# A change to a kernel

A Trainium2 kernel in raw Bass. Each change is traced through the code before it is run; then its result is given, and at the end why.

## The inputs

The reference program's inputs, by name, type and shape:

~~~text
x: float32 [2, 1024, 256]
cond_1024: float32 [2, 256]
L0_cond_weight: float32 [256, 256]
L0_ffn_W_in: float32 [256, 1024]
L0_ffn_b_in: float32 [1024]
L0_ffn_W_out: float32 [1024, 256]
L0_ffn_b_out: float32 [256]
L1_cond_W_f: float32 [256, 256]
L1_cond_b_f: float32 [256]
L1_cond_W_i: float32 [256, 256]
L1_cond_b_i: float32 [256]
L1_cond_W_h: float32 [256, 256]
L1_cond_b_h: float32 [256]
L1_ffn_gate_weight: float32 [8, 256]
L1_ffn_shared_gate_up: float32 [1876, 256]
L1_ffn_shared_down: float32 [256, 938]
L1_ffn_experts_gate_up: float32 [8, 1876, 256]
L1_ffn_experts_down: float32 [8, 256, 938]
~~~

## The kernel

This version passes the check below. Parts that the changes do not touch are left out, as marked.

~~~python
import concourse.bass as bass
from concourse import mybir
from contextlib import ExitStack
F32 = mybir.dt.float32
F16 = mybir.dt.float16
BF16 = mybir.dt.bfloat16
I32 = mybir.dt.int32
U32 = mybir.dt.uint32
ALU = mybir.AluOpType
ACT = mybir.ActivationFunctionType
AX = mybir.AxisListType
ABSMAX = bass.bass_isa.ReduceOp.absmax
P = 128
BATCH, SEQ, D = 2, 1024, 256
TOK = BATCH * SEQ
DC = D // P
FF = 1024
FC = FF // P
E = 8
TOPK = 2
I = 938
IC = -(-I // P)
HALF = I // 2
PAIRS = 2 * DC
DU = IC * D // PAIRS
PAIR = I + DU
SHIFT = PAIR
EW = PAIRS * PAIR
BANK = 512
BLK = 512
NB = TOK // BLK
PAIRS_H = NB * FC // 2
T = TOK // P
JT = TOPK * TOK // P + E
KT = T + JT
RING = 5
ROUTED = (T - 1) // RING
LAST = (KT - 1) // RING
FIRST_LATE = 2
SPLIT_TO = ROUTED + E - FIRST_LATE
assert 1 + ROUTED * RING == T and 1 + LAST * RING == KT
ROW = D + 4
INV, WGT, DST = D, D + 1, D + 2
SLOTS = (JT + 1) * P
OUTR = TOK + P
SHARED_SLOT = E - 1
ROUND = 1.5 * 2.0 ** 23
ROUND256 = ROUND * 256
EPS = 1e-8
TINY = 1e-30
TOP = 2.0 ** 14
STEPS = 4
BESIDE = {10: [(0, 1)], 11: [(0, 2)], 12: [(0, 3)], 13: [(1, 0), (1, 1)], 14: [(1, 2)], 15: [(1, 3)]}
SENDS = {9 + n: range(8 * n, 8 * n + 8) for n in range(4)}
TURN = (6, 7)
LOGITS, CHOOSE, PLACE = 6, 8, 9
LOGIT_BANKS = (2, 1)
def adaln_ffn_moe(nc, x_t, cond_t, cond_w, w_in_t, w_out, bias, rec_w, gate_w, experts, out):
    moved = nc.dram_tensor("moved_rows", (SLOTS, ROW), F32, kind="Internal").ap()
    ctx = ExitStack()
    with ctx:
        def sb(name, shape, dt=F32):
            return ctx.enter_context(nc.sbuf_tensor(name, shape, dt))
        def sem(name):
            return ctx.enter_context(nc.semaphore(name))
        W = sb("weight_slots", [P, SHIFT + E * EW])
        Wh = W[:].bitcast(F16)
        def chunks(ap, c):
            return ap.rearrange("p (c n) -> p c n", c=c)
        def raw(e):
            return e * EW + SHIFT
        NX = DC * TOK
        x0 = chunks(W[:, 0:NX], DC)
        condw = chunks(W[:, NX:NX + DC * D], DC)
        condw_b = W[:, NX + DC * D:NX + 3 * DC * D].rearrange("p (b c n) -> p b c n", b=BATCH, c=DC)
        condw2 = chunks(W[:, NX + 3 * DC * D:NX + 4 * DC * D], DC)
        at = raw(1)
        win_raw = chunks(W[:, at:at + FC * D], FC)
        wout_q = W[:, at:at + FC * D // 2].bitcast(F16).rearrange("p (c n) -> p c n", c=FC)
        at += FC * D
# ... lines 81 to 83 left out
        at = raw(2)
# ... lines 85 to 89 left out
        def hid(b, f):
            g = raw(5) - FC * TOK + (b * FC + f) * BLK
            return W[:, g:g + BLK]
        def hid_pair(m):
            g = raw(5) - FC * TOK + 2 * m * BLK
            return W[:, g:g + 2 * BLK]
        def hid_halves(m):
            g = raw(5) - FC * TOK + 2 * (m - 2) * BLK
            return Wh[:, 2 * g:2 * g + 4 * BLK].rearrange("p (q h n) -> p q h n", q=2, h=2)
        assert raw(5) - FC * TOK - 4 * BLK >= raw(1) + 2 * FC * D
        def gsum(b, c):
            g = at + b * BLK // SEQ * (T // BATCH * ROW) + (b % (SEQ // BLK) * DC + c) * BLK
            return W[:, g:g + BLK]
# ... lines 103 to 106 left out
        rt = chunks(W[:, a5:a5 + 8 * P], 8)
# ... lines 108 to 119 left out
        bia = sb("bia", [P, 16])
# ... lines 121 to 126 left out
        before = sb("before", [P, P], BF16)
# ... lines 128 to 146 left out
        tile_v = sb("tile_v", [1, KT + 1], I32)
# ... lines 148 to 153 left out
        winv = sb("winv", [P, 2, E + 1])
        xin = sb("xin", [P, RING, ROW])
        gup_inv = sb("gup_inv", [P, KT + 1])
        out_wgt = sb("out_wgt", [P, KT + 1])
        y_scale = sb("y_scale", [P, KT])
        dst = sb("dst", [P, KT + 1], I32)
        xT = sb("xT", [P, 2, DC, P], F16)
        work = sb("work", [P, 2 * I])
        silu = work[:, 0:I].rearrange("p (b n) -> p b n", b=2)
        h = work[:, I:2 * I]
        x0_hi = chunks(work[:, 0:DC * BLK], DC)
        x1r = chunks(work[:, 0:4 * D], 4)
        h_inv = sb("h_inv", [P, 3])
        hn = sb("hn", [P, IC * P])
        h_T = sb("h_T", [P, 2, IC, P], F16)
        yb = sb("yb", [P, RING, D])
        idx = sb("idx", [P, RING], U32)
        ps = ctx.enter_context(nc.psum_tensor("ps", [P, 8 * BANK], F32))
        def bank(b, a=0, n=BANK):
            return ps[:, b * BANK + a:b * BANK + a + n]
        def unit_views(slot, p, unit):
            a = slot * EW + (p * PAIR + unit * I)
            n = (I, DU)[unit]
            return W[:, bass.ds(a + SHIFT, n)], Wh[:, bass.ds(a * 2, n)], Wh[:, bass.ds(a * 2 + n, n)]
        ld_cond = sem("ld_cond")
        ld_small = sem("ld_small")
        ld_win = sem("ld_win")
        ld_wout = sem("ld_wout")
        ld_shared = sem("ld_shared")
        consts = sem("consts")
        ident_ok = sem("ident_ok")
        blank_ok = sem("blank_ok")
        blank_out = sem("blank_out")
        dve_step = sem("dve_step")
        pool_step = sem("pool_step")
# ... lines 189 to 234 left out
        logits_kept = sem("logits_kept")
        shifted = sem("shifted")
        exp_done = sem("exp_done")
        chosen_ready = sem("chosen_ready")
        rank_done = sem("rank_done")
# ... lines 240 to 251 left out
        low_done = sem("low_done")
        split_done = sem("split_done")
        xT_raw = sem("xT_raw")
        xT_ready = sem("xT_ready")
        meta_ready = sem("meta_ready")
        g_done = sem("g_done")
        u_done = sem("u_done")
        silu_ready = sem("silu_ready")
        h_ready = sem("h_ready")
        h_step = sem("h_step")
        yscale_ready = sem("yscale_ready")
        hn_ready = sem("hn_ready")
        t_done = sem("t_done")
        hT_high = sem("hT_high")
        hT_low = sem("hT_low")
        d_done = sem("d_done")
        y_ready = sem("y_ready")
        idx_ready = sem("idx_ready")
        add_turn = sem("add_turn")
        added = sem("added")
        ld_x = [sem(f"ld_x{b}") for b in range(NB)]
        stored = [sem(f"stored{u}") for u in range(4)]
        xin_ready = [sem(f"xin_ready{u}") for u in range(RING)]
        ld_exp = [sem(f"ld_exp{e}") for e in range(ROUTED)]
        ld_late = sem("ld_late")
        block = ctx.enter_context(nc.Block())
        @block.sync
        def _(sp):
            sp.dma_start(cond[:], cond_t).then_inc(ld_cond, 16)
            sp.dma_start(condw, cond_w).then_inc(ld_cond, 16)
            for b in range(NB):
                t = slice(b * BLK, (b + 1) * BLK)
                sp.dma_start(x1[:, :, t], x_t[:, :, t]).then_inc(ld_x[b], 16)
            sp.dma_start(win_raw, w_in_t).then_inc(ld_win, 16)
            sp.dma_start(bia[:], bias).then_inc(ld_small, 16)
            sp.dma_start(wout, w_out).then_inc(ld_wout, 16)
            sp.dma_start(recw, rec_w).then_inc(ld_small, 16)
            sp.dma_start(gatew[:], gate_w).then_inc(ld_small, 16)
            sp.dma_start(W[:, raw(SHARED_SLOT):raw(SHARED_SLOT) + EW], experts[E]).then_inc(ld_shared, 16)
            sp.wait_ge(blank_ok, 1)
            sp.dma_start(moved.rearrange("(j p) n -> p j n", p=P),
                         blank.unsqueeze(1).to_broadcast([P, JT + 1, ROW])).then_inc(blank_out, 16)
            def load_expert(e):
                sp.dma_start(W[:, raw(e):raw(e) + EW], experts[e]).then_inc(ld_exp[e], 16)
            sp.wait_ge(xq_ready, NB)
            sp.wait_ge(xs_mm, NB * DC)
            load_expert(0)
            sp.wait_ge(mm2_done, NB * DC)
# ... lines 300 to 303 left out
            def load_x(j, u):
                sp.dma_start(xin[:, u, :], moved[bass.ds(j * P, P), :]).then_inc(xin_ready[u], 16)
            def load_late(e):
                if e > FIRST_LATE:
                    sp.wait_ge(ld_late, 16 * (e - FIRST_LATE))
                sp.dma_start(W[:, raw(e):raw(e) + EW], experts[e]).then_inc(ld_late, 16)
            sp.wait_ge(hid_ready, BATCH * DC)
            load_late(2)
# ... lines 312 to 338 left out
            load_x(JT, 0)
            sp.wait_ge(xin_ready[0], 16 * (JT // RING + 1))
            sp.wait_ge(added, 16 * (KT + 2))
        @block.gpsimd
        def _(pool):
            G = nc.gpsimd
# ... lines 345 to 353 left out
            G.memset(hn[:, I:IC * P], 0.0).then_inc(consts, 1)
            G.memset(tile_v[0:1, 0:T], 0).then_inc(consts, 1)
            G.memset(tile_at[0:1, 0:T], 2 * SHARED_SLOT * EW).then_inc(consts, 1)
            pool.wait_ge(pool_step, 5)
            G.affine_select(out=ident[:], in_=ident[:], compare_op=ALU.not_equal, fill=1.0, base=0,
# ... lines 359 to 364 left out
            G.tensor_copy(iota_f[:], iota_i[:]).then_inc(consts, 1)
            pool.wait_ge(ident_ok, 1)
            G.tensor_copy(ident_h[:], ident[:]).then_inc(consts, 1)
            pool.wait_ge(blank_ok, 1)
            for q in range(2):
                G.dma_start(out[TOK + q * 64:TOK + q * 64 + 64, :], blank[q * 64:q * 64 + 64, 0:D])\
                    .then_inc(added, 16)
            pool.wait_ge(xmax_part, 1)
            G.partition_all_reduce(amax[:, 9:10], amax[:, 8:9], P, ABSMAX).then_inc(xmax_all, 1)
            pool.wait_ge(ld_small, 16 * 3)
            pool.wait_ge(xs_mm, NB * DC)
            for c in range(DC):
                G.tensor_scalar(x1[:, c, :], x1[:, c, :], b_out[:, c:c + 1], 1.0, ALU.add, ALU.mult)\
                    .then_inc(xb_ready, 1)
            pool.wait_ge(wstat_ready, 1)
            pool.wait_ge(wint_done, 2 * DC)
            for f in range(FC):
                G.tensor_scalar(wout[:, f, :], wout[:, f, :], wstat[:, 6, f:f + 1], ROUND, ALU.mult, ALU.add)\
                    .then_inc(wq_step, 1)
            pool.wait_ge(wq_step, FC)
            G.tensor_scalar(wout, wout, ROUND + 127.0, ROUND - 128.0, ALU.min, ALU.max).then_inc(wq_step, 1)
            pool.wait_ge(wq_step, FC + 1)
            G.tensor_scalar(wout_q, wout, -ROUND, 1.0, ALU.add, ALU.mult).then_inc(woutq_ready, 1)
            pool.wait_ge(wtop_part, 1)
            G.partition_all_reduce(wtop[:, 1:2], wtop[:, 0:1], P, ABSMAX).then_inc(wtop_all, 1)
            def full_max(v):
                pool.wait_ge(wmax_part, v + 1)
                pool.sem_inc(max_turn, 1)
                G.partition_all_reduce(all_max[:], own_max[:], P, ABSMAX).then_inc(wmax_all, 1)
# ... lines 394 to 397 left out
            for n in range(NB * FC):
                pool.wait_ge(hclamp, n // 2 + 1)
                G.tensor_scalar(hid(*divmod(n, FC)), hid(*divmod(n, FC)), -ROUND, wsf[:, n % FC:n % FC + 1],
                                ALU.add, ALU.mult).then_inc(hscaled, 1)
            pool.wait_ge(wscale_ready, 1)
# ... lines 403 to 416 left out
            def add(i, u):
                G.tensor_copy(idx[:, u:u + 1].bitcast(I32), dst[:, bass.ds(i, 1)]).then_inc(idx_ready, 1)
                pool.wait_ge(y_ready, i + 1)
                pool.wait_ge(added, (i + 2) * 16)
                pool.wait_ge(idx_ready, i + 1)
                pool.sem_inc(add_turn, 1)
                G.indirect_dma_start(out, bass.IndirectOffsetOnAxis(ap=idx[:, u:u + 1], axis=0), yb[:, u, :],
                                     None, compute_op=ALU.add).then_inc(added, 16)
# ... lines 425 to 454 left out
        def _(act):
            A = nc.scalar.activation
# ... lines 457 to 474 left out
            for b in range(NB):
                t = slice(b * BLK, (b + 1) * BLK)
                A(x0[:, :, t], x0[:, :, t], ACT.Identity, bias=big[:, 0:1], scale=sc[:, 2:3]).then_inc(xround, 1)
            for g in range(NB * FC):
                b, f = divmod(g, FC)
# ... lines 480 to 483 left out
            for m in range(PAIRS_H + 2):
                if m < PAIRS_H:
                    A(hid_pair(m), hid_pair(m), ACT.Identity, bias=big[:, 0:1], scale=sc[:, 4:5]).then_inc(hround, 1)
                if m >= 2:
                    act.wait_ge(hscaled, 2 * (m - 1))
# ... lines 489 to 492 left out
            def gates(n):
                b, c = divmod(n, DC)
                t = slice(b * BLK, (b + 1) * BLK)
                act.wait_ge(rec_done, n + 1)
                a = 3 * (n % 2)
                A(fgate[:, c, t], bank(a), ACT.Sigmoid, bias=b_rec[:, 0, c:c + 1])
                A(igate[:, c, t], bank(a + 1), ACT.Sigmoid, bias=b_rec[:, 1, c:c + 1])
                A(cand[:, c, t], bank(a + 2), ACT.Identity, bias=b_rec[:, 2, c:c + 1]).then_inc(gates_done, 1)
            for n in range(NB * DC):
                gates(n)
# ... lines 503 to 507 left out
            def drain_rows(t0):
                for t in range(t0, t0 + 4):
                    act.wait_ge(rowt_done, t0 + 4)
                    if t >= 4:
                        act.wait_ge(rows_ready, t - 3)
                    A(hrow[:, t % 4, :], bank(t // 2 % 2, t % 2 * D, D), ACT.Copy).then_inc(rows_raw, 1)
            drain_rows(0)
            drain_rows(4)
            gate_ps = ps[:, 0:2 * BANK].rearrange("p (b n) -> p b n", b=2)[:, :, 0:HALF]
            def silu_of(k, first=False):
                act.wait_ge(g_done, k + 1)
                act.wait_ge(meta_ready, k + 1)
                if not first:
                    act.wait_ge(h_ready, k)
                A(silu, gate_ps, ACT.Silu, scale=gup_inv[:, bass.ds(k, 1)]).then_inc(silu_ready, 1)
            def drain_y(i, u):
                act.wait_ge(d_done, i + 1)
                act.wait_ge(yscale_ready, i + 1)
                A(yb[:, u, :], bank(6, 0, D), ACT.Copy, scale=y_scale[:, bass.ds(i, 1)]).then_inc(y_ready, 1)
            def drain_x(k):
                act.wait_ge(xT_raw, k + 1)
                A(xT[:].rearrange("p s c t -> p (s c t)"), bank(7, 0, D).bitcast(F16), ACT.Copy).then_inc(xT_ready, 1)
            def high_h(k):
                act.wait_ge(t_done, k + 1)
                A(h_T[:, 0].rearrange("p c t -> p (c t)"), ps[:, 4 * BANK:6 * BANK], ACT.Copy).then_inc(hT_high, 1)
            def norm_h(k):
                act.wait_ge(h_step, k * 3 + 3)
                A(hn[:, 0:I], h, ACT.Copy, scale=h_inv[:, 2:3]).then_inc(hn_ready, 1)
            def high_halves(e, step):
                v = e + 1
                act.wait_ge(wscale_ready, v + 1)
                for p in range(2 * step - 4, 2 * step - 2):
                    for unit in range(2):
                        src, hi, _ = unit_views(e, p, unit)
                        act.wait_ge(low_done, v * (2 * PAIRS) + (2 * p + unit + 1))
                        A(hi, src, ACT.Copy, scale=wscale[:, unit:unit + 1]).then_inc(high_done, 1)
            drain_x(0)
            for u in range(4):
                act.wait_ge(stored[u], 16 * T // 4)
            for k in range(T):
                silu_of(k, k == 0)
                if k in TURN:
                    drain_rows(T // 2 + 4 * TURN.index(k))
                drain_x(k + 1)
                if k >= 2:
                    if k >= 2 + RING:
                        act.wait_ge(added, (k + 1 - RING) * 16 + 16)
                    drain_y(k - 2, (k - 2) % RING)
                if k >= 1:
                    high_h(k - 1)
                if k == 0:
                    act.wait_ge(consts, 11)
                norm_h(k)
                if k == CHOOSE:
                    act.wait_ge(shifted, 1)
                    A(rt[:, 1, :], rt[:, 0, :], ACT.Exp).then_inc(exp_done, 1)
                for e, step in BESIDE.get(k, ()):
                    if step >= 2:
                        high_halves(e, step)
            for steps, splits in (((ROUTED, SPLIT_TO), True), ((SPLIT_TO, LAST), False)):
                with act.Fori(*steps) as q:
                    for u in range(RING):
                        k = q * RING + (u + 1)
                        silu_of(k)
                        drain_x(q * RING + (u + 2))
                        act.wait_ge(added, (q * RING + (u + 3 - RING)) * 16)
                        drain_y(q * RING + (u - 1), (u - 1) % RING)
                        high_h(q * RING + u)
                        norm_h(k)
                        if splits and u in (2, 3):
                            high_halves(q - (ROUTED - FIRST_LATE), u)
            act.wait_ge(added, 16 * (KT - RING + 1))
            drain_y(KT - 2, (KT - 2) % RING)
            high_h(KT - 1)
            act.wait_ge(added, 16 * (KT - RING + 2))
            drain_y(KT - 1, (KT - 1) % RING)
        @block.vector
        def _(dve):
            steps = [0]
            def then(ins):
                steps[0] += 1
                ins.then_inc(dve_step, 1)
                dve.wait_ge(dve_step, steps[0])
            V = nc.vector
# ... lines 592 to 601 left out
            def weight_scale(w, a):
                then(V.tensor_reduce(wstat[:, a, :], w, AX.X, ALU.max, apply_absolute_value=True))
                then(V.tensor_scalar(wstat[:, a, :], wstat[:, a, :], EPS, None, ALU.max))
                then(V.reciprocal(wstat[:, a + 1, :], wstat[:, a, :]))
                V.tensor_scalar(wstat[:, a + 2, :], wstat[:, a + 1, :], 127.0, None, ALU.mult)
                return V.tensor_scalar(wstat[:, a + 3, :], wstat[:, a, :], 1.0 / 127.0, None, ALU.mult)
# ... lines 608 to 616 left out
            for b in range(NB):
                for c in range(DC):
# ... lines 619 to 622 left out
                    if n == 2:
                        dve.wait_ge(ld_wout, 16)
                        weight_scale(wout, 4).then_inc(wstat_ready, 1)
                        dve.wait_ge(wstat_ready, 1)
                        V.tensor_reduce(wtop[:, 0:1], wstat[:, 7, :], AX.X, ALU.max).then_inc(wtop_part, 1)
            then(ins)
            V.tensor_reduce(amax[:, 8:9], amax[:, 0:8], AX.X, ALU.max).then_inc(xmax_part, 1)
            dve.wait_ge(xmax_all, 1)
            then(V.tensor_scalar(sc[:, 0:1], amax[:, 9:10], EPS, None, ALU.max))
# ... lines 632 to 635 left out
            for b in range(NB):
                t = slice(b * BLK, (b + 1) * BLK)
                dve.wait_ge(xround, b + 1)
                then(V.tensor_scalar(x0[:, :, t], x0[:, :, t], ROUND - 32768.0, ROUND + 32767.0, ALU.max, ALU.min))
                then(V.tensor_scalar(x0_hi, x0[:, :, t], ROUND, ROUND256, ALU.subtract, ALU.add))
                then(V.tensor_scalar(xq[:, 0, :, t], x0_hi, ROUND256, None, ALU.subtract))
                V.scalar_tensor_tensor(xq[:, 1, :, t], x0[:, :, t], ROUND, xq[:, 0, :, t], ALU.subtract,
                                       ALU.subtract).then_inc(xq_ready, 1)
            def maxima(slot, half):
                pairs = W[:, bass.ds(raw(slot) + half * 2 * PAIR, 2 * PAIR)].rearrange("p (q n) -> p q n", q=2)
                V.tensor_reduce(part_max[:, 0, half:half + 1], pairs[:, :, 0:I], AX.XY, ALU.max,
                                apply_absolute_value=True)
                V.tensor_reduce(part_max[:, 1, half:half + 1], pairs[:, :, I:PAIR], AX.XY, ALU.max,
                                apply_absolute_value=True).then_inc(max_step, 1)
            def own_maximum(v):
                dve.wait_ge(max_step, v * 2 + 2)
                V.tensor_reduce(own_max[:], part_max[:], AX.X, ALU.max).then_inc(wmax_part, 1)
            def weight_scales(v):
                dve.wait_ge(wmax_all, v + 1)
                col = bass.ds(v, 1)
                V.tensor_scalar(winv[:, :, col], all_max[:].unsqueeze(2), TINY, 1.0 / TOP, ALU.max, ALU.mult)
                V.tensor_scalar(winv_now[:], all_max[:], TINY, 1.0 / TOP, ALU.max, ALU.mult).then_inc(winv_ready, 1)
                dve.wait_ge(winv_ready, v + 1)
                V.reciprocal(wscale[:], winv_now[:]).then_inc(wscale_ready, 1)
                dve.wait_ge(wscale_ready, v + 1)
            for n in range(NB * FC):
                b, f = divmod(n, FC)
                dve.wait_ge(gelu_done, n + 1)
                if n in (20, 26):
                    dve.wait_ge(ld_shared, 16)
                    maxima(SHARED_SLOT, int(n == 26))
                if n == 27:
                    own_maximum(0)
                if n == 30:
                    weight_scales(0)
                ins = V.tensor_reduce(amax[:, 10 + n:11 + n], hid(b, f), AX.X, ALU.max,
                                      apply_absolute_value=True)
            then(ins)
            V.tensor_reduce(amax[:, 42:43], amax[:, 10:42], AX.X, ALU.max).then_inc(hmax_part, 1)
            dve.wait_ge(hmax_all, 1)
            then(V.tensor_scalar(sc[:, 5:6], amax[:, 43:44], EPS, None, ALU.max))
            then(V.reciprocal(sc[:, 6:7], sc[:, 5:6]))
            V.tensor_scalar(sc[:, 7:8], sc[:, 5:6], 1.0 / 32767.0, None, ALU.mult)
# ... lines 679 to 684 left out
            def split_hidden(m):
                if m < PAIRS_H:
                    dve.wait_ge(hround, m + 1)
                    V.tensor_scalar(hid_pair(m), hid_pair(m), ROUND + 32767.0, ROUND - 32768.0, ALU.min, ALU.max)\
                        .then_inc(hclamp, 1)
                if m >= 2:
                    dve.wait_ge(hhigh, m - 1)
                    halves = hid_halves(m - 2)
                    V.tensor_tensor(halves[:, :, 1, :], hid_pair(m - 2).rearrange("p (q n) -> p q n", q=2),
                                    halves[:, :, 0, :], ALU.subtract).then_inc(hq_ready, 1)
            def drain_x1(b):
                dve.wait_ge(xb_ready, DC)
                for c in range(DC):
                    g = DC * b + c
                    t = slice(b * BLK, (b + 1) * BLK)
                    dve.wait_ge(mm2_done, g + 1)
                    V.scalar_tensor_tensor(x1[:, c, t], bank(g), wtop[:, 3:4], x1[:, c, t], ALU.mult, ALU.add)\
                        .then_inc(x1_ready, 1)
            def low_halves(slot, v, pairs):
                for p in pairs:
                    for unit in range(2):
                        src, hi, lo = unit_views(slot, p, unit)
                        dve.wait_ge(high_done, v * (2 * PAIRS) + (2 * p + unit + 1))
                        V.scalar_tensor_tensor(lo, src, wscale[:, unit:unit + 1], hi, ALU.mult, ALU.subtract)\
                            .then_inc(low_done, 1)
                if p == PAIRS - 1:
                    dve.wait_ge(low_done, v * (2 * PAIRS) + (2 * PAIRS + 2))
                    dve.sem_inc(split_done, 1)
            def weight_step(e, step):
                if step < 2:
                    maxima(e, step)
                    if step == 1:
                        own_maximum(e + 1)
                else:
                    low_halves(e, e + 1, range(2 * step - 4, 2 * step - 2))
# ... lines 720 to 728 left out
            def gate_sum(b, c):
                t = slice(b * BLK, (b + 1) * BLK)
                n = DC * b + c + 1
                dve.wait_ge(gates_done, n)
                then(V.scalar_tensor_tensor(gsum(b, c), fgate[:, c, t], EPS, igate[:, c, t], ALU.add, ALU.add))
                V.reciprocal(gsum(b, c), gsum(b, c)).then_inc(inv_ready, 1)
            def recur(bb, c):
                t = slice(bb * SEQ, (bb + 1) * SEQ)
                dve.wait_ge(decay_ready, DC * (bb + 1) * (SEQ // BLK))
                f = fgate[:, c, t]
                V.tensor_tensor_scan(hT[:, c, t], f, f, cond[:, c, bb:bb + 1], ALU.mult, ALU.bypass)
                dve.wait_ge(info_ready, DC * (bb + 1) * (SEQ // BLK))
                suffix = cand[:, c, t]
                then(V.tensor_tensor_scan(suffix[:, ::-1], f[:, ::-1], f[:, ::-1], 1.0, ALU.mult, ALU.bypass))
                i = igate[:, c, t]
                then(V.tensor_tensor(i, i, suffix, ALU.mult))
                then(V.tensor_tensor_scan(suffix, i, i, 0.0, ALU.add, ALU.bypass))
                V.tensor_tensor(hT[:, c, t], hT[:, c, t], suffix, ALU.add).then_inc(hid_ready, 1)
# ... lines 747 to 763 left out
            def keep_logits(half):
                dve.wait_ge(logits_done, half + 1)
                V.tensor_copy(rt[:, 7, half * P // 2:(half + 1) * P // 2], bank(LOGIT_BANKS[half], 0, P // 2)).then_inc(logits_kept, 1)
                dve.wait_ge(logits_kept, half + 1)
            def take_shared_meta(k):
                dve.wait_ge(rows_ready, k + 1)
                V.tensor_tensor(gup_inv[:, k:k + 1], rows[:, k, INV:INV + 1], winv[:, 0, 0:1], ALU.mult)
                V.tensor_copy(out_wgt[:, k:k + 1], winv[:, 1, 0:1])
                V.tensor_copy(dst[:, k:k + 1], rowid[:, k:k + 1]).then_inc(meta_ready, 1)
# ... lines 773 to 785 left out
            def te(i):
                return rt[:, i, :].rearrange("p (t e) -> p t e", e=E)
            def per_tile(i):
                return r1[:, i, :].unsqueeze(2).to_broadcast([P, T, E])
            def choose():
                logits = te(7)
                then(V.tensor_reduce(r1[:, 0, :], logits, AX.X, ALU.max))
                V.tensor_tensor(te(0), logits, per_tile(0), ALU.subtract).then_inc(shifted, 1)
                dve.wait_ge(exp_done, 1)
                then(V.tensor_reduce(r1[:, 1, :], te(1), AX.X, ALU.add))
                then(V.reciprocal(r1[:, 2, :], r1[:, 1, :]))
# ... lines 797 to 815 left out
            def keep_ranks():
                dve.wait_ge(rank_done, 1)
                V.tensor_copy(te(7), bank(0, 0, P).rearrange("p (t e) -> p t e", e=E))
                V.tensor_copy(rt[:, 5, :].rearrange("p (e t) -> p e t", e=E),
                              bank(0, P, P).rearrange("p (t e) -> p e t", e=E)).then_inc(ranks_kept, 1)
                dve.wait_ge(ranks_kept, 1)
            def place():
# ... lines 823 to 827 left out
                then(V.tensor_scalar(r8[:, 1, :], r8[:, 0, :], ROUND, ROUND, ALU.add, ALU.subtract))
                then(V.tensor_scalar(r8[:, 2, :], r8[:, 1, :], 1.0, None, ALU.max))
                then(V.tensor_tensor_scan(r8[:, 3, :], r8[:, 2, :], r8[:, 2, :], 0.0, ALU.add, ALU.bypass))
                then(V.tensor_tensor(r8[:, 4, :], r8[:, 3, :], r8[:, 2, :], ALU.subtract))
                then(V.tensor_scalar(r8[:, 5, :], r8[:, 4, :], float(P), None, ALU.mult))
                then(V.tensor_tensor(rt[:, 5, :], rt[:, 6, :], rt[:, 5, :], ALU.subtract))
                then(V.tensor_tensor(te(7), te(7), et.rearrange("p e t -> p t e"), ALU.add))
                then(V.tensor_tensor(te(7), te(7), r8[:, 5, :].unsqueeze(1).to_broadcast([P, T, E]), ALU.add))
                for k in range(TOPK):
                    then(V.tensor_tensor(te(3 + k), te(3 + k), te(7), ALU.mult))
                    then(V.tensor_reduce(topf[:, k, :], te(3 + k), AX.X, ALU.add))
                V.tensor_copy(slot_of[:], topf[:])
                V.tensor_copy(rows[:, :, WGT:WGT + 1], r1[:, 6, :].unsqueeze(2)).then_inc(route_ready, 1)
                then(V.tensor_tensor(owner_f, r8[0:1, 3, :].unsqueeze(1).to_broadcast([1, JT + 1, E]),
                                     iota_f[0:1, :].unsqueeze(2).to_broadcast([1, JT + 1, E]), ALU.is_le))
                then(V.tensor_reduce(owner_r[:], owner_f, AX.X, ALU.add))
                then(V.tensor_scalar(owner_r[:], owner_r[:], E - 1.0, None, ALU.min))
                V.tensor_scalar(tile_v[0:1, T:KT + 1], owner_r[:], 1.0, None, ALU.add)
                V.tensor_scalar(tile_at[0:1, T:KT + 1], owner_r[:], 2.0 * EW, None, ALU.mult).then_inc(owner_ready, 1)
            up_ps = ps[:, 2 * BANK:4 * BANK].rearrange("p (b n) -> p b n", b=2)[:, :, 0:HALF]
            def times_up(k, first=False):
                dve.wait_ge(u_done, k + 1)
                dve.wait_ge(silu_ready, k + 1)
                if not first:
                    dve.wait_ge(hn_ready, k)
                V.tensor_tensor(h.rearrange("p (b n) -> p b n", b=2), silu, up_ps, ALU.mult).then_inc(h_ready, 1)
                dve.wait_ge(h_ready, k + 1)
                V.tensor_reduce(h_inv[:, 0:1], h, AX.X, ALU.max, apply_absolute_value=True).then_inc(h_step, 1)
                dve.wait_ge(h_step, k * 3 + 1)
                V.tensor_scalar(h_inv[:, 1:2], h_inv[:, 0:1], TINY, 1.0 / TOP, ALU.max, ALU.mult).then_inc(h_step, 1)
                dve.wait_ge(h_step, k * 3 + 2)
                V.reciprocal(h_inv[:, 2:3], h_inv[:, 1:2]).then_inc(h_step, 1)
                one = bass.ds(k, 1)
                V.scalar_tensor_tensor(y_scale[:, one], h_inv[:, 1:2], gup_inv[:, one], out_wgt[:, one], ALU.mult,
                                       ALU.mult).then_inc(yscale_ready, 1)
            def take_meta(k, u, loaded, v):
                dve.wait_ge(*loaded)
                one = bass.ds(k, 1)
                V.tensor_tensor(gup_inv[:, one], xin[:, u, INV:INV + 1], winv[:, 0, bass.ds(v, 1)], ALU.mult)
                V.tensor_tensor(out_wgt[:, one], xin[:, u, WGT:WGT + 1], winv[:, 1, bass.ds(v, 1)], ALU.mult)
                V.tensor_copy(dst[:, one], xin[:, u, DST:DST + 1].bitcast(I32)).then_inc(meta_ready, 1)
            def low_h(k):
                dve.wait_ge(hT_high, k + 1)
                V.tensor_tensor(h_T[:, 1].rearrange("p c t -> p (c t)"), ps[:, 4 * BANK:6 * BANK],
                                h_T[:, 0].rearrange("p c t -> p (c t)"), ALU.subtract).then_inc(hT_low, 1)
            def scales_of(k):
                return dve.value_load(tile_v[0:1, bass.ds(k, 1)], min_val=0, max_val=E)
            for k in range(T):
                times_up(k, k == 0)
# ... lines 877 to 880 left out
                else:
                    take_meta(T, 0, (xin_ready[0], 16), scales_of(T))
                if k < 4:
                    gate_sum(2 + k // 2, k % 2)
                elif k < 6:
                    recur(1, k - 4)
                if k in TURN:
                    make_rows(T // 2 + 4 * TURN.index(k))
                if k == CHOOSE:
                    choose()
                beside = BESIDE.get(k, ())
                for e, step in beside:
                    if step < 2:
                        if step == 0:
                            dve.wait_ge(ld_exp[e], 16)
                        weight_step(e, step)
                    if step == 2:
                        weight_scales(e + 1)
                if k >= 1:
                    low_h(k - 1)
                if k == PLACE:
                    keep_ranks()
                    place()
                for e, step in beside:
                    if step >= 2:
                        weight_step(e, step)
            for steps_, splits in (((ROUTED, SPLIT_TO), True), ((SPLIT_TO, LAST), False)):
                with dve.Fori(*steps_) as q:
                    for u in range(RING):
                        k = q * RING + (u + 1)
                        times_up(k)
                        i = q * RING + (u + 2)
                        more, v = divmod(u + 1, RING)
                        take_meta(i, v, (xin_ready[v], (q + (more + 1 - ROUTED)) * 16), scales_of(i))
                        e = q - (ROUTED - FIRST_LATE)
                        if splits and u < 2:
                            if u == 0:
                                dve.wait_ge(ld_late, (q - (ROUTED - 1)) * 16)
                            weight_step(e, u)
                        if splits and u == 2:
                            weight_scales(q + (FIRST_LATE - ROUTED + 1))
                        low_h(q * RING + u)
                        if splits and u in (2, 3):
                            weight_step(e, u)
            low_h(KT - 1)
        @block.tensor
        def _(pe):
            M = nc.tensor.matmul
            pe.wait_ge(condw_ready, BATCH * DC)
            n = 0
            for b in range(NB):
# ... lines 932 to 980 left out
                                    start=(f == 0 and not low), stop=(f == FC - 1 and low == 1))
                        if f == FC - 1:
                            ins.then_inc(mm2_done, 1)
            def turn_rows(t0):
                for t in range(t0, t0 + 4):
                    for c in range(DC):
                        ins = nc.tensor.transpose(bank(t // 2 % 2, (t % 2 * DC + c) * P, P),
                                                  hT[:, c, t * P:(t + 1) * P], ident[:])
                    ins.then_inc(rowt_done, 1)
            pe.wait_ge(ld_small, 16 * 3)
            for n in range(NB * DC):
                if n == NB * DC - 1:
                    pe.wait_ge(gates_done, n)
                    pe.wait_ge(hid_ready, DC)
                    turn_rows(0)
                b, o = divmod(n, DC)
                a = 3 * (n % 2)
                pe.wait_ge(x1_ready, max(DC * (b + 1), a + 3))
                if n >= 2:
                    pe.wait_ge(gates_done, n - 1)
# ... lines 1001 to 1012 left out
            def logits(half):
                for t in range(half * T // 2, (half + 1) * T // 2):
                    for c in range(DC):
                        ins = M(bank(LOGIT_BANKS[half], t % (T // 2) * E, E), hT[:, c, t * P:(t + 1) * P], gatew[:, c, :],
                                start=(c == 0), stop=(c == DC - 1))
                ins.then_inc(logits_done, 1)
# ... lines 1019 to 1021 left out
            pe.wait_ge(gates_done, NB * DC)
            def turn_x(row, loaded):
                pe.wait_ge(*loaded)
                halves = row[:, 0:D].bitcast(F16)
                to = bank(7, 0, D).bitcast(F16)
                for q in range(2 * DC):
                    ins = nc.tensor.transpose(to[:, q * P:(q + 1) * P], halves[:, q * P:(q + 1) * P], ident_h[:])
                ins.then_inc(xT_raw, 1)
            def product(which, at):
                for c in range(DC):
                    a = 2 * PAIR * (2 * c + which)
                    for part, low in ((0, 0), (0, 1), (1, 0)):
                        for b in range(2):
                            ins = M(bank(2 * which + b, 0, HALF), xT[:, part, c, :],
                                    Wh[:, bass.ds(at + (a + low * I + b * HALF), HALF)],
                                    start=(c == 0 and part == 0 and low == 0), stop=(c == DC - 1 and part == 1))
                return ins
            def gate_up(k, at, first=False):
                pe.wait_ge(xT_ready, k + 1)
                if not first:
                    pe.wait_ge(silu_ready, k)
                product(0, at).then_inc(g_done, 1)
                if not first:
                    pe.wait_ge(h_ready, k)
                product(1, at).then_inc(u_done, 1)
            def down(i, at, first=False):
                pe.wait_ge(hT_low, i + 1)
                if not first:
                    pe.wait_ge(y_ready, i)
                for c in range(IC):
                    a = 2 * (c // 2 * PAIR + I) + c % 2 * D
                    for part, low in ((0, 0), (0, 1), (1, 0)):
                        ins = M(bank(6, 0, D), h_T[:, part, c, :], Wh[:, bass.ds(at + (a + low * DU), D)],
                                start=(c == 0 and part == 0 and low == 0), stop=(c == IC - 1 and part == 1))
                ins.then_inc(d_done, 1)
            def turn_h(i, first=False):
                pe.wait_ge(hn_ready, i + 1)
                if not first:
                    pe.wait_ge(hT_low, i)
                for c in range(IC):
                    ins = nc.tensor.transpose(bank(4, c * P, P), hn[:, c * P:(c + 1) * P], ident[:])
                ins.then_inc(t_done, 1)
            def weights_of(k):
                v = pe.value_load(tile_v[0:1, bass.ds(k, 1)], min_val=0, max_val=E)
                pe.wait_ge(split_done, v + 1)
                return place_of(k)
            def place_of(k):
                return pe.value_load(tile_at[0:1, bass.ds(k, 1)], min_val=0, max_val=2 * SHARED_SLOT * EW)
            shared = 2 * SHARED_SLOT * EW
            pe.wait_ge(consts, 11)
            turn_x(rows[:, 0, :], (rows_ready, 1))
            pe.wait_ge(split_done, 1)
            pe.wait_ge(rows_raw, 8)
            pe.wait_ge(logits_kept, 1)
            for k in range(T):
                if k - 1 in TURN:
                    pe.wait_ge(rows_raw, T // 2 + 4 * (TURN.index(k - 1) + 1))
                if k - 1 == LOGITS:
                    pe.wait_ge(logits_kept, 2)
                if k - 1 == PLACE:
                    pe.wait_ge(ranks_kept, 1)
                gate_up(k, shared, k == 0)
                if k in TURN:
                    pe.wait_ge(silu_ready, k + 1)
                    pe.wait_ge(hid_ready, BATCH * DC)
                    turn_rows(T // 2 + 4 * TURN.index(k))
                if k == LOGITS:
                    pe.wait_ge(rows_raw, 12)
                    logits(1)
                if k + 1 < T:
                    turn_x(rows[:, k + 1, :], (rows_ready, k + 2))
                else:
                    turn_x(xin[:, 0, :], (xin_ready[0], 16))
                if k >= 2:
                    down(k - 2, shared, k == 2)
                if k >= 1:
                    turn_h(k - 1, k == 1)
                if k == PLACE:
                    pe.wait_ge(silu_ready, k + 1)
                    pe.wait_ge(chosen_ready, 1)
                    flat = chosen[:].rearrange("p t e -> p (t e)")
                    M(bank(0, 0, P), before[:], flat, start=True, stop=True)
                    M(bank(0, P, P), ones[:], flat, start=True, stop=True).then_inc(rank_done, 1)
            pe.wait_ge(owner_ready, 1)
            with pe.Fori(ROUTED, LAST) as q:
                for u in range(RING):
                    k = q * RING + (u + 1)
                    gate_up(k, weights_of(k))
                    more, v = divmod(u + 1, RING)
                    turn_x(xin[:, v, :], (xin_ready[v], (q + (more + 1 - ROUTED)) * 16))
                    down(q * RING + (u - 1), place_of(q * RING + (u - 1)))
                    turn_h(q * RING + u)
            down(KT - 2, place_of(KT - 2))
            turn_h(KT - 1)
            down(KT - 1, place_of(KT - 1))
def kernel(**inputs):
    import numpy as np
    import concourse.bacc as bacc
    from concourse.bass_utils import run_bass_kernel_spmd as run
    def part(a, c):
        return np.ascontiguousarray(a.reshape(c, P, -1).transpose(1, 0, 2))
    n = {k: np.asarray(v) for k, v in inputs.items()}
    def expert(gate_up, down):
        gu = part(gate_up.T, DC).reshape(P, PAIRS, I)
        dn = part(np.pad(down.T, ((0, IC * P - I), (0, 0))), IC).reshape(P, PAIRS, DU)
        return np.concatenate([gu, dn], 2).reshape(P, EW)
    all_experts = [expert(n["L1_ffn_experts_gate_up"][e], n["L1_ffn_experts_down"][e]) for e in range(E)]
    all_experts.append(expert(n["L1_ffn_shared_gate_up"], n["L1_ffn_shared_down"]))
    bias = [part(n["L0_ffn_b_in"][:, None], FC)[:, :, 0], part(n["L0_ffn_b_out"][:, None], DC)[:, :, 0]]
    bias += [part(n[f"L1_cond_b_{g}"][:, None], DC)[:, :, 0] for g in "fih"]
    arrays = {
        "x_t": part(n["x"].reshape(TOK, D).T, DC),
# ... lines 1134 to 1136 left out
        "w_out": part(n["L0_ffn_W_out"], FC),
        "bias": np.concatenate(bias, 1),
        "rec_w": np.ascontiguousarray(np.stack([part(n[f"L1_cond_W_{g}"].T, DC) for g in "fih"], 1)),
        "gate_w": part(n["L1_ffn_gate_weight"].T, DC),
# ... lines 1141 to 1143 left out
    args = [nc.dram_tensor(f"in_{k}", a.shape, F32, kind="ExternalInput").ap() for k, a in arrays.items()]
    out = nc.dram_tensor("out_rows", (OUTR, D), F32, kind="ExternalOutput").ap()
# ... lines 1146 to 1149 left out
~~~

## The check

Each version is built for the chip and then run in the instruction-level simulator with its race detector on. The run must end, and the outputs must be finite and agree with the reference within bounds. A version can fail by a data race, a semaphore race, a deadlock, NaN or inf, wrong values, a read of memory that it has not written, or a refusal by the build. The simulator fills memory that was never written with NaN and refuses most reads of bytes that still belong to an earlier tile.

## Change 1, to the kernel above

~~~diff
--- before.py
+++ after.py
@@ -49,6 +49,7 @@
 EPS = 1e-8
 TINY = 1e-30
 TOP = 2.0 ** 14
+TOP_SUM = 2.0 ** 15
 STEPS = 4
 BESIDE = {10: [(0, 1)], 11: [(0, 2)], 12: [(0, 3)], 13: [(1, 0), (1, 1)], 14: [(1, 2)], 15: [(1, 3)]}
 SENDS = {9 + n: range(8 * n, 8 * n + 8) for n in range(4)}
@@ -176,6 +177,7 @@
             n = (I, DU)[unit]
             return W[:, bass.ds(a + SHIFT, n)], Wh[:, bass.ds(a * 2, n)], Wh[:, bass.ds(a * 2 + n, n)]
         ld_cond = sem("ld_cond")
+        ld_bias = sem("ld_bias")
         ld_small = sem("ld_small")
         ld_win = sem("ld_win")
         ld_wout = sem("ld_wout")
@@ -258,6 +260,7 @@
         u_done = sem("u_done")
         silu_ready = sem("silu_ready")
         h_ready = sem("h_ready")
+        h_summed = sem("h_summed")
         h_step = sem("h_step")
         yscale_ready = sem("yscale_ready")
         hn_ready = sem("hn_ready")
@@ -283,11 +286,11 @@
                 t = slice(b * BLK, (b + 1) * BLK)
                 sp.dma_start(x1[:, :, t], x_t[:, :, t]).then_inc(ld_x[b], 16)
             sp.dma_start(win_raw, w_in_t).then_inc(ld_win, 16)
-            sp.dma_start(bia[:], bias).then_inc(ld_small, 16)
+            sp.dma_start(bia[:], bias).then_inc(ld_bias, 16)
             sp.dma_start(wout, w_out).then_inc(ld_wout, 16)
+            sp.dma_start(W[:, raw(SHARED_SLOT):raw(SHARED_SLOT) + EW], experts[E]).then_inc(ld_shared, 16)
             sp.dma_start(recw, rec_w).then_inc(ld_small, 16)
             sp.dma_start(gatew[:], gate_w).then_inc(ld_small, 16)
-            sp.dma_start(W[:, raw(SHARED_SLOT):raw(SHARED_SLOT) + EW], experts[E]).then_inc(ld_shared, 16)
             sp.wait_ge(blank_ok, 1)
             sp.dma_start(moved.rearrange("(j p) n -> p j n", p=P),
                          blank.unsqueeze(1).to_broadcast([P, JT + 1, ROW])).then_inc(blank_out, 16)
@@ -371,7 +374,7 @@
                     .then_inc(added, 16)
             pool.wait_ge(xmax_part, 1)
             G.partition_all_reduce(amax[:, 9:10], amax[:, 8:9], P, ABSMAX).then_inc(xmax_all, 1)
-            pool.wait_ge(ld_small, 16 * 3)
+            pool.wait_ge(ld_bias, 16)
             pool.wait_ge(xs_mm, NB * DC)
             for c in range(DC):
                 G.tensor_scalar(x1[:, c, :], x1[:, c, :], b_out[:, c:c + 1], 1.0, ALU.add, ALU.mult)\
@@ -520,6 +523,9 @@
                 if not first:
                     act.wait_ge(h_ready, k)
                 A(silu, gate_ps, ACT.Silu, scale=gup_inv[:, bass.ds(k, 1)]).then_inc(silu_ready, 1)
+            def sum_h(k):
+                act.wait_ge(h_ready, k + 1)
+                A(work[:, 0:I], h, ACT.Abs, accum_out=h_inv[:, 0:1]).then_inc(h_summed, 1)
             def drain_y(i, u):
                 act.wait_ge(d_done, i + 1)
                 act.wait_ge(yscale_ready, i + 1)
@@ -531,7 +537,7 @@
                 act.wait_ge(t_done, k + 1)
                 A(h_T[:, 0].rearrange("p c t -> p (c t)"), ps[:, 4 * BANK:6 * BANK], ACT.Copy).then_inc(hT_high, 1)
             def norm_h(k):
-                act.wait_ge(h_step, k * 3 + 3)
+                act.wait_ge(h_step, k * 2 + 2)
                 A(hn[:, 0:I], h, ACT.Copy, scale=h_inv[:, 2:3]).then_inc(hn_ready, 1)
             def high_halves(e, step):
                 v = e + 1
@@ -549,6 +555,10 @@
                 if k in TURN:
                     drain_rows(T // 2 + 4 * TURN.index(k))
                 drain_x(k + 1)
+                sum_h(k)
+                if k == CHOOSE:
+                    act.wait_ge(shifted, 1)
+                    A(rt[:, 1, :], rt[:, 0, :], ACT.Exp).then_inc(exp_done, 1)
                 if k >= 2:
                     if k >= 2 + RING:
                         act.wait_ge(added, (k + 1 - RING) * 16 + 16)
@@ -558,9 +568,6 @@
                 if k == 0:
                     act.wait_ge(consts, 11)
                 norm_h(k)
-                if k == CHOOSE:
-                    act.wait_ge(shifted, 1)
-                    A(rt[:, 1, :], rt[:, 0, :], ACT.Exp).then_inc(exp_done, 1)
                 for e, step in BESIDE.get(k, ()):
                     if step >= 2:
                         high_halves(e, step)
@@ -570,6 +577,7 @@
                         k = q * RING + (u + 1)
                         silu_of(k)
                         drain_x(q * RING + (u + 2))
+                        sum_h(k)
                         act.wait_ge(added, (q * RING + (u + 3 - RING)) * 16)
                         drain_y(q * RING + (u - 1), (u - 1) % RING)
                         high_h(q * RING + u)
@@ -661,12 +669,12 @@
             for n in range(NB * FC):
                 b, f = divmod(n, FC)
                 dve.wait_ge(gelu_done, n + 1)
-                if n in (20, 26):
+                if n in (6, 12):
                     dve.wait_ge(ld_shared, 16)
-                    maxima(SHARED_SLOT, int(n == 26))
-                if n == 27:
+                    maxima(SHARED_SLOT, int(n == 12))
+                if n == 13:
                     own_maximum(0)
-                if n == 30:
+                if n == 20:
                     weight_scales(0)
                 ins = V.tensor_reduce(amax[:, 10 + n:11 + n], hid(b, f), AX.X, ALU.max,
                                       apply_absolute_value=True)
@@ -851,11 +859,11 @@
                 if not first:
                     dve.wait_ge(hn_ready, k)
                 V.tensor_tensor(h.rearrange("p (b n) -> p b n", b=2), silu, up_ps, ALU.mult).then_inc(h_ready, 1)
-                dve.wait_ge(h_ready, k + 1)
-                V.tensor_reduce(h_inv[:, 0:1], h, AX.X, ALU.max, apply_absolute_value=True).then_inc(h_step, 1)
-                dve.wait_ge(h_step, k * 3 + 1)
-                V.tensor_scalar(h_inv[:, 1:2], h_inv[:, 0:1], TINY, 1.0 / TOP, ALU.max, ALU.mult).then_inc(h_step, 1)
-                dve.wait_ge(h_step, k * 3 + 2)
+            def h_scales(k):
+                dve.wait_ge(h_summed, k + 1)
+                V.tensor_scalar(h_inv[:, 1:2], h_inv[:, 0:1], TINY, 1.0 / TOP_SUM, ALU.max, ALU.mult)\
+                    .then_inc(h_step, 1)
+                dve.wait_ge(h_step, k * 2 + 1)
                 V.reciprocal(h_inv[:, 2:3], h_inv[:, 1:2]).then_inc(h_step, 1)
                 one = bass.ds(k, 1)
                 V.scalar_tensor_tensor(y_scale[:, one], h_inv[:, 1:2], gup_inv[:, one], out_wgt[:, one], ALU.mult,
@@ -896,6 +904,7 @@
                         weight_step(e, step)
                     if step == 2:
                         weight_scales(e + 1)
+                h_scales(k)
                 if k >= 1:
                     low_h(k - 1)
                 if k == PLACE:
@@ -919,6 +928,7 @@
                             weight_step(e, u)
                         if splits and u == 2:
                             weight_scales(q + (FIRST_LATE - ROUTED + 1))
+                        h_scales(k)
                         low_h(q * RING + u)
                         if splits and u in (2, 3):
                             weight_step(e, u)
@@ -987,7 +997,7 @@
                         ins = nc.tensor.transpose(bank(t // 2 % 2, (t % 2 * DC + c) * P, P),
                                                   hT[:, c, t * P:(t + 1) * P], ident[:])
                     ins.then_inc(rowt_done, 1)
-            pe.wait_ge(ld_small, 16 * 3)
+            pe.wait_ge(ld_small, 16 * 2)
             for n in range(NB * DC):
                 if n == NB * DC - 1:
                     pe.wait_ge(gates_done, n)
@@ -1036,11 +1046,12 @@
                                     Wh[:, bass.ds(at + (a + low * I + b * HALF), HALF)],
                                     start=(c == 0 and part == 0 and low == 0), stop=(c == DC - 1 and part == 1))
                 return ins
-            def gate_up(k, at, first=False):
+            def gate(k, at, first=False):
                 pe.wait_ge(xT_ready, k + 1)
                 if not first:
                     pe.wait_ge(silu_ready, k)
                 product(0, at).then_inc(g_done, 1)
+            def up(k, at, first=False):
                 if not first:
                     pe.wait_ge(h_ready, k)
                 product(1, at).then_inc(u_done, 1)
@@ -1061,10 +1072,8 @@
                 for c in range(IC):
                     ins = nc.tensor.transpose(bank(4, c * P, P), hn[:, c * P:(c + 1) * P], ident[:])
                 ins.then_inc(t_done, 1)
-            def weights_of(k):
-                v = pe.value_load(tile_v[0:1, bass.ds(k, 1)], min_val=0, max_val=E)
-                pe.wait_ge(split_done, v + 1)
-                return place_of(k)
+            def owner_of(k):
+                return pe.value_load(tile_v[0:1, bass.ds(k, 1)], min_val=0, max_val=E)
             def place_of(k):
                 return pe.value_load(tile_at[0:1, bass.ds(k, 1)], min_val=0, max_val=2 * SHARED_SLOT * EW)
             shared = 2 * SHARED_SLOT * EW
@@ -1080,7 +1089,8 @@
                     pe.wait_ge(logits_kept, 2)
                 if k - 1 == PLACE:
                     pe.wait_ge(ranks_kept, 1)
-                gate_up(k, shared, k == 0)
+                gate(k, shared, k == 0)
+                up(k, shared, k == 0)
                 if k in TURN:
                     pe.wait_ge(silu_ready, k + 1)
                     pe.wait_ge(hid_ready, BATCH * DC)
@@ -1106,10 +1116,18 @@
             with pe.Fori(ROUTED, LAST) as q:
                 for u in range(RING):
                     k = q * RING + (u + 1)
-                    gate_up(k, weights_of(k))
-                    more, v = divmod(u + 1, RING)
-                    turn_x(xin[:, v, :], (xin_ready[v], (q + (more + 1 - ROUTED)) * 16))
-                    down(q * RING + (u - 1), place_of(q * RING + (u - 1)))
+                    if u == 0:
+                        v, at = owner_of(k), {0: place_of(k)}
+                    pe.wait_ge(split_done, v + 1)
+                    gate(k, at[u])
+                    if u < 2:
+                        at[u - 2] = place_of(q * RING + (u - 1))
+                    if u < RING - 1:
+                        v, at[u + 1] = owner_of(q * RING + (u + 2)), place_of(q * RING + (u + 2))
+                    up(k, at[u])
+                    more, w = divmod(u + 1, RING)
+                    turn_x(xin[:, w, :], (xin_ready[w], (q + (more + 1 - ROUTED)) * 16))
+                    down(q * RING + (u - 1), at[u - 2])
                     turn_h(q * RING + u)
             down(KT - 2, place_of(KT - 2))
             turn_h(KT - 1)
~~~

### Trace

1. The diff, in order:
   - `TOP_SUM` is a new constant, 2^15. New semaphores are `ld_bias` and `h_summed`.
   - SP: the `bia` load counts on `ld_bias`. The shared-expert load moves ahead of `recw` and `gatew`.
   - Pool waits `ld_bias` 16 instead of `ld_small` 48.
   - ACT: new `sum_h` (reads `h`, writes `work[:, 0:I]` and `h_inv[:, 0:1]`). `norm_h` waits `k * 2 + 2`. The Exp at `CHOOSE` moves up.
   - DVE: the shared maxima move to n = 6 and 12, `own_maximum(0)` to 13, `weight_scales(0)` to 20. The max reduce is removed and `h_scales` now stands before `low_h`.
   - PE: waits `ld_small` 32. `gate_up` splits into `gate` and `up`. Loop values are kept in `v` and `at`.

2. Load counts. `ld_small` now has two producers, 32 in total. The printed PE wait is 32, so it means both loads are complete; Pool's `ld_bias` 16 is one complete load. Other readers of `bia`: `gates` reads `b_rec` after `rec_done`. Has PE still seen the bias arrive? PE waits `x1_ready`; `drain_x1` waits `xb_ready, DC`; Pool raises that after `ld_bias`. Transitively closed. The gelu's reader of the input bias and its wait are left out, so they are not judged.

3. Shared load order. SP has no wait between the old and new positions, so the load never depended on `recw`. The target is still slot 7, semaphore `ld_shared`. DVE waits `ld_shared` 16 before n = 6, and slot 7 is not part of `hid`, which ends at `raw(5)`. The moved read is covered.

4. Earlier maxima. At n = 6 and 12 `max_step` reaches 1 and 2; at n = 13 `own_maximum(0)` waits 2. At n = 20 DVE waits `wmax_all` 1. Could Pool be held behind something DVE gives only after n = 20? The printed Pool work before `full_max` needs, among others, `xmax_part`, `wstat_ready`, `wint_done` and `wtop_part`. `wstat` and `wtop_part` come from DVE's first loop, and `xmax_part` right after it. `hmax_part` follows the whole loop, so a wait for it ahead of `full_max(0)` would equally have blocked the old n = 30. The call itself is left out, and no printed line makes a cycle.

5. New ACT instruction. In and out are [128, 938] fp32 in SBUF and the accumulator is a [P,1] fp32 column. The Trainium skill's ScalarE pages give ACTIVATE an accumulator output that adds fp32 results along the free dimension, and list abs as present in every table set. Each step needs a fresh sum for correct values; nothing printed passes an old value in. The operands are legal.

6. Is `silu` overwritten while DVE reads it? `sum_h(k)` waits `h_ready, k + 1`, raised on completion by the product that reads `silu`. Step 0 waits 1, step 8 waits 9, step KT-1 waits KT. The next `silu_of` rewrites the same columns after `norm_h(k)`, which waited `h_step` 2k+2; those increments follow DVE's wait on `h_summed, k + 1`. The two ACT writes are ordered by completion.

7. `h` and `h_inv` reuse. `times_up(k+1)` rewrites `h` after `hn_ready` k+1. That completion has `h_summed` k+1 behind it, so both ACT readers are done. `h_inv[:, 0:1]` is read by the DVE scalar op that raises `h_step` to 2k+1; `norm_h(k)` waits 2k+2, and `sum_h(k+1)` follows it. Column 2 is rewritten in `h_scales(k+1)` after `times_up(k+1)` has waited `hn_ready` k+1. Column 1 goes through the wait for 2k+1 before the reciprocal and the y-scale read. Same-engine reads after writes therefore have semaphores, as the DVE page of the Trainium skill demands.

8. `h_step` arithmetic: two increments per step. k = 0 waits 1 then 2; k = 16 waits 33 then 34; last: 2·KT. ACT waits the same upper value, and no removed third increment is still awaited. `yscale_ready` still rises once per tile, and `drain_y(k-2)` needs only earlier ones. The inputs `gup_inv` and `out_wgt` for k were completed before ACT passed `meta_ready, k + 1`, and `times_up(k)` waited on that `silu_ready`.

9. Values. Scaled entries are h·2^15/sum|h|, at most 32768, below fp16's 65504. With values spread over 938 columns a typical entry is near 35, and hi plus low fp16 keeps small residue. `y_scale` uses the same `h_inv[:, 1:2]`, so the factor cancels exactly in intent. A zero row gives TINY/2^15, about 3e-35, with a finite reciprocal times zero. No inf and no scale mismatch.

10. Deadlock at k = 8. DVE does `times_up(8)`, then `choose`, which waits `exp_done`, then `h_scales(8)`. Would ACT reach `norm_h(8)` first? The Exp now stands after `sum_h(8)`, whose `h_ready` 9 precedes `choose`, and before `norm_h(8)`. `shifted` comes from `choose` itself. The circle that the old position would have made is open.

11. k = 6 and 7. DVE may sit in `make_rows` before `h_scales`. ACT's `drain_rows` comes before `sum_h`. PE's `turn_rows` needs `silu_ready` k+1 and `hid_ready` 4, produced by `recur` by k = 5. At k = 6 none needs `norm_h(6)`, and at k = 7 none needs `norm_h(7)`. The body of `make_rows` is left out; rows drained by ACT are available.

12. k = 15 and the routed loop. `take_meta(k+1)` now precedes `h_scales(k)`, so normalisation waits for the next tile's load. ACT's `drain_x(k+1)` needed the PE transpose of that same tile before `norm_h(k)` already. At u = 2 `weight_scales` needs Pool's full maximum. If Pool waits `y_ready` k-1 first, that comes from `drain_y(k-2)`, standing before `norm_h(k)`, with its `low_h(k-2)` already issued one step earlier. At u = 0 the `ld_late` wait also delays `norm_h`; SP's exact waits there are left out, while `low_h(k-1)` was behind that wait before too. At step 9, `keep_ranks` comes after `h_scales(9)` and `low_h(8)`; PE's `turn_h(8)` and the rank product need neither of them. High and low weight halves still follow `norm_h` and `low_h`.

13. PE values. u = 0: k = 5q+1, `at[0]` is its place, `at[-2]` is tile 5q-1, used by `down(5q-1)`. u = 1: `at[-1]` is tile 5q, matching `down`. u = 2 uses `at[0]`, tile 5q+1; u = 4 uses `at[2]`, tile 5q+3. `v` for tile k is loaded one trip earlier, and the `xin` slot is renamed `w`, so it is not clobbered. u = 4 loads nothing beyond; q+1 reloads at u = 0. The last trip reaches tile KT-1, inside KT+1 columns. `owner_ready` precedes all loads, and `split_done, v + 1` guards both products. About six values are live, and loads per trip fall from 15 to 12.

14. PSUM. `gate` waits `silu_ready` k for banks 0 and 1, `up` waits `h_ready` k for banks 2 and 3. `sum_h` touches only SBUF, so no bank gains a reader.

15. Weighing. No fault follows from printed lines. The riskiest new access is `sum_h` overwriting the `silu` columns, closed by `act.wait_ge(h_ready, k + 1)` before it and the `h_step` wait after it. The remaining doubt lies in left-out waits around the bias load and SP's late loads. The forecast is a pass.

Verdict before the run: it passes the check (chance of passing: 84 in 100).

### Result

The version passed the check.

## Why change 1 passed

A near version deadlocked:

~~~text
DeadlockException: Deadlock detected!
simulate(): machine quiescent with 20 timeline(s) still parked — deadlock:
  core 0 I-108: parked on SemWait { wait: SyncWait { sync_type: semaphore, id: 166, ant_name: Some("sent"), wait_mode: sem_ge_imm, wait_value: Some(512), wait_reg: None }, receive_overhead_ns: 0 }
  core 0 I-1281: parked on SemWait { wait: SyncWait { sync_type: semaphore, id: 185, ant_name: Some("h_step"), wait_mode: sem_ge_imm, wait_value: Some(18), wait_reg: None }, receive_overhead_ns: 8 }
[cut]
~~~

From that version to this one:

~~~diff
--- before.py
+++ after.py
@@ -557,4 +557,7 @@
                 drain_x(k + 1)
                 sum_h(k)
+                if k == CHOOSE:
+                    act.wait_ge(shifted, 1)
+                    A(rt[:, 1, :], rt[:, 0, :], ACT.Exp).then_inc(exp_done, 1)
                 if k >= 2:
                     if k >= 2 + RING:
@@ -566,7 +569,4 @@
                     act.wait_ge(consts, 11)
                 norm_h(k)
-                if k == CHOOSE:
-                    act.wait_ge(shifted, 1)
-                    A(rt[:, 1, :], rt[:, 0, :], ACT.Exp).then_inc(exp_done, 1)
                 for e, step in BESIDE.get(k, ()):
                     if step >= 2:
~~~

The easiest place to break is `k == CHOOSE`, step 8. DVE runs `times_up(8)`, then `choose()`, which raises `shifted` and stops at `dve.wait_ge(exp_done, 1)`. The change puts `h_scales(k)` after `choose()`, so the `h_step` increments for step 8 come only once ACT has done the Exp.

ACT's `norm_h(8)` waits `h_step` for 8 * 2 + 2 = 18. In this version the Exp stands after `sum_h(k)` and before `norm_h(k)`. `sum_h(8)` needs only `h_ready` 9, which `times_up(8)` has already given, and `shifted` needs nothing further from ACT. The order is therefore acyclic.

The near version had the Exp after `norm_h(k)`. Its run names I-1281 parked on `h_step` 18: ACT waits for `h_scales(8)`, while DVE must be waiting in `choose()` for `exp_done`. DVE's own line is cut from the message, so that half comes from the code. The `sent` 512 wait is likely a consequence, since its lines are left out.

In the kernel before the change, all three `h_step` increments stood inside `times_up`, ahead of `choose()`, so the late Exp was harmless there. The deciding rule is from the code: each engine passes its waits in program order, and two engines must not each wait for what the other issues only after its own wait.

The trace in hindsight. The forecast was right. Step 10 decided it: it found the circle that the old Exp position would have made and the lines that open it. Step 13 is false where it says "`v` for tile k is loaded one trip earlier": for u = 1 to 4 it is loaded one `u` step earlier in the same trip, and for u = 0 in its own step. Its count of 15 loads down to 12 holds. "About six values are live" there was a guess. Steps 2, 4, 11 and 12 left doubts on left-out lines (the input bias reader, the place of `full_max`, `make_rows`, SP's late loads); the pass settles these for the simulator. A chip was not run.

To carry over. When semaphore increments move out of one helper to a later place on the same engine, list every wait that engine now passes first, and check that the engine supplying each such wait is not itself stopped on the moved increments.
